# A change to a kernel

A Trainium2 kernel in raw Bass. Each change is traced through the code before it is run; then its result is given, and at the end why.

## The inputs

From the reference program:

~~~python
kernel_name = 'mk_gnn_preln_d2_gnn_r8_6b074a'
~~~

The reference program's inputs, by name, type and shape:

~~~text
x: float32 [1250, 512]
src: int32 [21250]
dst: int32 [21250]
edge_attr_128: float32 [21250, 128]
L0_gnn_Wl0: float32 [512, 512]
L0_gnn_bl0: float32 [512]
L0_gnn_Wr0: float32 [512, 512]
L0_gnn_Wl1: float32 [512, 512]
L0_gnn_bl1: float32 [512]
L0_gnn_Wr1: float32 [512, 512]
L1_gnn_W1: float32 [512, 640]
L1_gnn_b1: float32 [512]
L1_gnn_W2: float32 [512, 512]
L1_gnn_b2: float32 [512]
L1_gnn_W_ih: float32 [1536, 512]
L1_gnn_W_hh: float32 [1536, 512]
L1_gnn_b_ih: float32 [1536]
L1_gnn_b_hh: float32 [1536]
L1_gnn_gamma: float32 [512]
L1_gnn_beta: float32 [512]
L1_gnn_run_mean: float32 [512]
L1_gnn_run_var: float32 [512]
~~~

## The kernel

This version passes the check below. Parts that the changes do not touch are left out, as marked.

~~~python
import concourse.bass as bass
from concourse import mybir
from contextlib import ExitStack
P = 128
N = 1250
D = 512
ED = 128
E = 21250
NT = -(-N // P)
NP = NT * P
LAST = N - (NT - 1) * P
KC = D // P
ET = -(-E // P)
FULL = E // P
TAIL = E - FULL * P
U = 3
TC = 172
ROWS2 = ET - P
EPS = 1e-5
# ... lines 20 to 33 stand in the diff
EB = 4
MB = 3
JOBS = []
for _c in range(NT):
    if _c < 2 * KC:
# ... lines 39 to 69 left out
def build_gnn(nc, x, src, dst, edge_attr, Wl0, bl0, Wr0, Wl1, bl1, Wr1, W1, b1, W2, b2, W_ih, W_hh,
              b_ih, b_hh, gamma, beta, run_mean, run_var, out, p_table, h_stash, xh_stash):
    f32, f32r, f16, i32 = mybir.dt.float32, mybir.dt.float32r, mybir.dt.float16, mybir.dt.int32
    ALU, ACT, AX = mybir.AluOpType, mybir.ActivationFunctionType, mybir.AxisListType
    weight_rows = {"Wl0": Wl0, "Wr0": Wr0, "Wl1": Wl1, "Wr1": Wr1, "W1a": W1, "W2": W2}
    for g, gate in enumerate("rzn"):
        weight_rows["ih_" + gate] = W_ih[g * D:(g + 1) * D, :]
        weight_rows["hh_" + gate] = W_hh[g * D:(g + 1) * D, :]
    with ExitStack() as ctx:
        KB = 1024
        top = [nc.sbuf_base + (-nc.sbuf_base) % 32]
        def region(nbytes):
            at = top[0]
# ... lines 83 to 85 left out
        class Part:
            def __init__(self, start, nbytes):
                self.at, self.end = start, start + nbytes
# ... lines 89 to 97 left out
        def part(nbytes):
            return Part(region(nbytes), nbytes)
        misc = part(13 * KB + KB // 4)
        ident = misc("ident", [P, P], f32)
        iota = misc("iota", [P, P], f32)
# ... lines 103 to 109 stand in the diff
        mv = misc("mv", [P, NT, 2], f32)
        ln = misc("ln", [P, 6, NT], f32)
        rstd = misc("rstd", [P, NT], f32)
        shift = misc("shift", [P, NT], f32)
        w1b_at = misc.at
        W1b_hi = misc("W1b_hi", [P, D], f32r)
        W1b_lo = misc("W1b_lo", [P, D], f32r)
        W1b_done = Part(w1b_at, 4 * KB)
# ... lines 118 to 127 stand in the diff
        feat = part(40 * KB)
        feat_at = feat.at
        hT_hi = feat("hT_hi", [P, NT, D], f32r)
        hT_lo = feat("hT_lo", [P, NT, D], f32r)
        x1 = Part(feat_at, 20 * KB)("x1", [P, NT, D], f32)
# ... lines 133 to 140 left out
        AT = sage("AT", [P, NT, NP], f32)
# ... lines 142 to 152 left out
        rows = Part(big, 50 * KB)
        dst_i = rows("dst_i", [P, 2, P], i32)
        src_i = rows("src_i", [P, 2, P], i32)
        real_i = rows("real_i", [P, P], i32)
        dst_f = rows("dst_f", [P, 2, P], f32)
        src_f = rows("src_f", [P, 2, P], f32)
        real_f = rows("real_f", [P, P], f32)
        ends = rows("ends", [P, 4], f32)
# ... lines 161 to 168 stand in the diff
        chunk_lo = rows("chunk_lo", [16, 1], f32)
        chunk_hi = rows("chunk_hi", [16, 1], f32)
        reach = rows("reach", [16, 4], f32)
        line = rows("line", [1, 8, 32], f32)
        line_i = rows("line_i", [1, 2, 32], i32)
        def inside(at, nbytes):
            return Part(big + int(at * KB), int(nbytes * KB))
        before = inside(0, 20)
# ... lines 177 to 183 stand in the diff
        eaT_hi = [edge(f"eaT_hi{j}", [P, 4 * P], f32r) for j in range(2)]
# ... lines 185 to 193 stand in the diff
        RT_lo = inside(0, 20)("RT_lo", [P, KC, NP], f32r)
        RT_hi = inside(46, 20)("RT_hi", [P, KC, NP], f32r)
        in_ta = inside(20, 4)
        ta = [in_ta(f"ta{j}", [P, D], f32) for j in range(2)]
        gru = inside(24, 22)
# ... lines 199 to 207 left out
        gathered = [in_xs(f"gathered{j}", [P, 2 * D], f32) for j in range(GB)]
# ... lines 209 to 219 left out
        bias = part(10 * KB)
# ... lines 221 to 229 left out
        ps = ctx.enter_context(nc.psum_tensor("ps", [P, 8 * D], f32))
        bank = [ps[:, b * D:(b + 1) * D] for b in range(8)]
        psA = [ps[:, 0:3 * D], ps[:, 3 * D:6 * D]]
        psT = [bank[6], bank[7]]
        psQ = [ps[:, 0:2 * D], ps[:, 2 * D:4 * D]]
        names = """idx_zero idx_loaded x_loaded const ends_made tables ends_bcast tile_tables
            reach_made reach_T tab_ready tab2_ready hot_ready hot_used counts_done counts_out ln_stats ln_sqrt ln_ready
# ... lines 237 to 252 stand in the diff
        block = ctx.enter_context(nc.Block())
        class Visits:
            def __init__(self, eng):
                self.eng, self.base, self.at = eng, [], []
            def load(self, c):
                if not self.at:
                    self.at.append(self.eng.value_load(tab[0:1, 16:17], min_val=1, max_val=700))
                while len(self.base) <= c:
                    k = len(self.base)
                    self.base.append(self.eng.value_load(tab[0:1, k:k + 1], min_val=-U * 700, max_val=ET))
                    self.at.append(self.eng.value_load(tab[0:1, 17 + k:18 + k], min_val=2, max_val=700))
            def of(self, c):
                self.load(c)
                return self.base[c], self.at[c], self.at[c + 1]
# ... lines 267 to 283 stand in the diff
            for t, a in ((dst_i, dst), (src_i, src)):
                sp.dma_start(t[:, 0, :], a[0:P * P].rearrange("(t p) -> t p", p=P)).then_inc(S["idx_loaded"], 16)
                sp.dma_start(t[0:FULL - P, 1, :], a[P * P:FULL * P].rearrange("(t p) -> t p", p=P))\
                  .then_inc(S["idx_loaded"], 16)
            sp.dma_start(dst_i[FULL - P:FULL - P + 1, 1, P - TAIL:P], dst[FULL * P:E].unsqueeze(0))\
              .then_inc(S["idx_loaded"], 16)
            sp.dma_start(src_i[FULL - P:FULL - P + 1, 1, :], src[E - P:E].unsqueeze(0)).then_inc(S["idx_loaded"], 16)
            sp.dma_start(real_i[0:FULL - P, :], dst[P * P:FULL * P].rearrange("(t p) -> t p", p=P))\
              .then_inc(S["idx_loaded"], 16)
            sp.dma_start(real_i[FULL - P:FULL - P + 1, :], dst[E - P:E].unsqueeze(0)).then_inc(S["idx_loaded"], 16)
            def stage_weights(w):
                if STAGED.index(w):
                    sp.wait_ge(S["tr_pe"], LAST_JOB[STAGED[STAGED.index(w) - 1]] + 1)
                rows_of = weight_rows[w]
                sp.dma_start(stage[:, :, 0:rows_of.shape[1]], rows_of.rearrange("(b p) k -> p b k", p=P))\
                  .then_inc(S["staged"], 16)
            sp.wait_ge(S["idx_loaded"], 16 * 8)
            stage_weights("Wl0")
            sp.wait_ge(S["x_loaded"], 32)
            for t, a in ((bl0_b, bl0), (bl1_b, bl1), (b1_b, b1), (G_b, run_var), (B_b, beta),
                         (za[0], gamma), (za[1], run_mean)):
                sp.dma_start(t[:, :], a.partition_broadcast(P)).then_inc(S["bias_loaded"], 16)
# ... lines 306 to 309 left out
            stage_weights("W2")
            sp.wait_ge(S["x1_made"], NT)
            for t, a in ((br_b, b_ih[0:D]), (bz_b, b_ih[D:2 * D]), (za[0], b_hh[0:D]), (za[1], b_hh[D:2 * D])):
                sp.dma_start(t[:, :], a.partition_broadcast(P)).then_inc(S["gate_bias"], 16)
            stage_weights("hh_r")
# ... lines 315 to 338 stand in the diff
            for w in ("ih_n", "hh_n", "ih_z", "hh_z"):
                stage_weights(w)
            for n in range(NT):
                size = P if n < NT - 1 else LAST
                if n >= 2:
                    sp.wait_ge(S["z_diff"], n - 1)
                else:
                    sp.wait_ge(S["n_made"], NT - 1 + n)
                sp.dma_start(te[n % 2][:, :], h_stash[:, n, :]).then_inc(h_loaded[n % 2], 16)
                if n >= 2:
                    sp.wait_ge(S["z_out"], n - 1)
                sp.dma_start(tf[n % 2][:, :], xh_stash[:, n, :]).then_inc(xh_loaded[n % 2], 16)
                if n >= 1:
                    sp.wait_ge(S["z_out"], n)
                    sp.dma_start(out[(n - 1) * P:n * P, :], tc[(n - 1) % 2][:, :])\
                      .then_inc(out_stored[(n - 1) % 2], 16)
            sp.wait_ge(S["z_out"], NT)
            sp.dma_start(out[(NT - 1) * P:N, :], tc[(NT - 1) % 2][0:LAST, :]).then_inc(out_stored[(NT - 1) % 2], 16)
            for j in range(2):
                sp.wait_ge(out_stored[j], 16 * (NT // 2))
        @block.gpsimd
        def _(pool):
            chain = [0]
            def link(ins):
                chain[0] += 1
                ins.then_inc(S["pool_chain"], 1)
                pool.wait_ge(S["pool_chain"], chain[0])
# ... lines 366 to 368 left out
            link(pool.affine_select(out=ident[:, :], in_=ident[:, :], compare_op=ALU.not_equal, fill=1.0,
                                    base=0, pattern=[[-1, P]], channel_multiplier=1))
# ... lines 371 to 380 left out
            pool.iota(iota16[:, :], pattern=[[1, NP]], base=0, channel_multiplier=0,
                      allow_small_or_imprecise_dtypes=True)
            pool.iota(iota[:, :], pattern=[[1, P]], base=0, channel_multiplier=0,
                      allow_small_or_imprecise_dtypes=True)
            pool.iota(window[:, :], pattern=[[P, NW]], base=0, channel_multiplier=0,
# ... lines 386 to 393 stand in the diff
                pool.tensor_tensor(xt[:, n, :], x1[:, n, :], h2[:, n, :], ALU.add).then_inc(S["xh_made"], 1)
            pool.memset(Racc[:, :, :], 0.0).then_inc(S["racc_zero"], 1)
# ... lines 396 to 427 stand in the diff
                pool.wait_ge(S["n_hn"], n + 1)
                pool.tensor_tensor(ta[n % 2][:, :], ta[n % 2][:, :], rn[:, n, :], ALU.mult).then_inc(S["n_mul"], 1)
                pool.wait_ge(S["n_mul"], n + 1)
                pool.tensor_tensor(ta[n % 2][:, :], ta[n % 2][:, :], bin_b[:, :], ALU.add).then_inc(S["n_bias"], 1)
            for n in range(NT):
# ... lines 433 to 439 left out
                pool.tensor_tensor(tf[n % 2][:, :], tf[n % 2][:, :], B_b[:, :], ALU.add).then_inc(S["z_base"], 1)
        @block.scalar
        def _(act):
# ... lines 443 to 476 left out
            def make_h(c):
# ... lines 478 to 481 left out
                act.activation(ht[c % 2][:, :], xt[:, c, :], ACT.Relu, bias=shift[:, c:c + 1],
                               scale=rstd[:, c:c + 1]).then_inc(S["h_made"], 1)
# ... lines 484 to 486 left out
            for c in range(NT):
                visits.load(c)
                act.wait_ge(S["counts_done"], c + 1)
                counts = psA[c % 2][:, 0:NP].rearrange("p (s d) -> p s d", s=NT)
# ... lines 491 to 514 left out
            for n in range(NT):
# ... lines 516 to 520 left out
                act.activation(ht[n % 2][:, :], za[n % 2][:, :], ACT.Relu).then_inc(S["g_made"], 1)
# ... lines 522 to 543 left out
            act.wait_ge(S["sv_done"], 2 * NT)
            def make_h2(n):
                act.activation(h2[:, n, :], x1[:, n, :], ACT.Relu, bias=shift[:, n:n + 1],
                               scale=rstd[:, n:n + 1]).then_inc(S["h2_made"], 1)
# ... lines 548 to 556 stand in the diff
                act.activation(eaT_hi[q % 2][:, 0:w], psT[q % 2][:, 0:w], ACT.Copy).then_inc(S["ea_hi"], 1)
            def relu_messages(n):
# ... lines 559 to 575 stand in the diff
                if g >= 2:
                    act.wait_ge(S["R_T"], g - 1)
                act.activation(Rtmp[g % 2][:, :], bank[4], ACT.Copy).then_inc(S["R_out"], 1)
            make_h2(0)
# ... lines 580 to 592 left out
                act.dma_start(h_stash[:, n, :], h2[:, n, :]).then_inc(S["h_stored"], 16)
                if n >= 2:
                    store_p(n - 2)
            store_p(NT - 2)
# ... lines 597 to 627 stand in the diff
                act.activation(RT_hi[:, 2 * half:2 * half + 2, nb * D:nb * D + w],
                               Racc[:, 2 * half:2 * half + 2, nb * D:nb * D + w], ACT.Copy).then_inc(S["RT_hi"], 1)
            for i in range(3 * KC):
                nb, oc = i // KC, i % KC
                act.wait_ge(S["agg_f"], i + 1)
                act.wait_ge(S["agg_done"], KC * (nb + 1))
                w = min(D, NP - nb * D)
                act.activation(RT_hi[:, oc, nb * D:nb * D + w], ta[i % 2][:, 0:w], ACT.Copy).then_inc(S["agg_hi"], 1)
                if i == 3:
                    act.wait_ge(S["RT_lo"], 6)
# ... lines 638 to 661 left out
        def _(dve):
            chain = [0]
            def link(ins):
                chain[0] += 1
                ins.then_inc(S["dve_chain"], 1)
                dve.wait_ge(S["dve_chain"], chain[0])
# ... lines 668 to 700 left out
            dve.tensor_copy(srcF[:, :], psT[0][:, 256:256 + TC]).then_inc(S["tile_tables"], 1)
# ... lines 702 to 717 left out
            dve.scalar_tensor_tensor(tab[0:1, 0:NT], line[0:1, 4, 15:15 + NT], -float(U), line[0:1, 0, 0:NT],
                                     ALU.mult, ALU.add).then_inc(S["tab_ready"], 1)
            link(dve.tensor_scalar(base_b[:, :], gends[:, 0, :], float(BASE_MAX), None, ALU.min))
            link(dve.tensor_tensor(gends[:, 2, :], gends[:, 1, :], base_b[:, :], ALU.subtract))
# ... lines 722 to 739 stand in the diff
            def ln_finish(k):
                a, b = LN_CHUNKS[k]
                dve.wait_ge(S["ln_sqrt"], k + 1)
                link(dve.reciprocal(ln[:, 2, a:b], ln[:, 1, a:b]))
# ... lines 744 to 749 left out
            def lo_part(name, k):
# ... lines 751 to 759 left out
                dve.tensor_tensor(lo, i, hi.bitcast(f32), ALU.subtract).then_inc(S["tr_lo"], 1)
# ... lines 761 to 764 left out
            for c in range(NT):
                base, v0, v1 = visits.of(c)
# ... lines 767 to 842 left out
            for n in range(NT):
# ... lines 844 to 848 left out
                if n < NT - 1:
                    last = stats(n)
                if n < KC:
                    lo_part("W1a", n)
                if n == KC:
                    lo_part("W1b", 0)
                if n == NT - 3:
# ... lines 856 to 887 stand in the diff
                dve.tensor_scalar(diag[c % 2][:, :], ident[:, :], cnt[:, c:c + 1], None, ALU.mult)\
                   .then_inc(S["diag_made"], 1)
            def cntb_copy(q):
                w = min(D, NP - q * D)
                dve.wait_ge(S["cntb_done"], min(NT, KC * (q + 1)))
                dve.tensor_copy(cntb[:, q * D:q * D + w], bank[(3, 4, 2)[q]][:, 0:w]).then_inc(S["cntb_out"], 1)
            lo_part("h2", 0)
            lo_part("h2", 1)
            dve.memset(ones_f[:, :], 1.0).then_inc(S["diag_made"], 1)
# ... lines 897 to 900 left out
            for n in range(NT):
# ... lines 902 to 910 left out
                dve.tensor_tensor(va[n % 2][:, :], bank[n % 2], b1_b[:, :], ALU.add).then_inc(S["p_made"], 1)
                if n == KC:
                    dve.wait_ge(S["gate_bias"], 64)
                    dve.tensor_tensor(br_b[:, :], br_b[:, :], za[0][:, :], ALU.add)
                    link(dve.tensor_tensor(bz_b[:, :], bz_b[:, :], za[1][:, :], ALU.add))
                    cntb_copy(0)
                if n == 2 * KC:
                    cntb_copy(1)
# ... lines 919 to 960 stand in the diff
                dve.wait_ge(S["RT_hi"], i + 1)
                dve.tensor_tensor(RT_lo[:, 2 * half:2 * half + 2, nb * D:nb * D + w],
                                  Racc[:, 2 * half:2 * half + 2, nb * D:nb * D + w],
                                  RT_hi[:, 2 * half:2 * half + 2, nb * D:nb * D + w].bitcast(f32), ALU.subtract)\
                   .then_inc(S["RT_lo"], 1)
            def agg_lo(i):
                nb, oc = i // KC, i % KC
                w = min(D, NP - nb * D)
                dve.wait_ge(S["agg_hi"], i + 1)
                dve.tensor_tensor(RT_lo[:, oc, nb * D:nb * D + w], ta[i % 2][:, 0:w],
                                  RT_hi[:, oc, nb * D:nb * D + w].bitcast(f32), ALU.subtract)\
                   .then_inc(S["agg_lo"], 1)
            for i in range(3 * KC):
                nb, oc = i // KC, i % KC
                w = min(D, NP - nb * D)
                dve.wait_ge(S["agg_done"], i + 1)
                if i >= 2:
                    dve.wait_ge(S["agg_lo"], i - 1)
                dve.scalar_tensor_tensor(ta[i % 2][:, 0:w], cntb[:, nb * D:nb * D + w], b2col[:, oc:oc + 1],
                                         bank[2 + i % 4][:, 0:w], ALU.mult, ALU.add).then_inc(S["agg_f"], 1)
# ... lines 981 to 1037 left out
        def _(pe):
# ... lines 1039 to 1041 left out
            for q, (lo, hi) in enumerate(((0, 2), (1, 3))):
                pe.matmul(psT[1][:, q * 256:q * 256 + P], ends_w[:, lo, :], ident[:, :], start=True, stop=True)
                last = pe.matmul(psT[1][:, q * 256 + P:q * 256 + ET], ends_w[0:ROWS2, hi, :],
                                 ident[0:ROWS2, 0:ROWS2], start=True, stop=True)
            last.then_inc(S["ends_bcast"], 1)
            for q, rows_f in enumerate((dst_f, src_f)):
                pe.transpose(psT[0][:, q * 256:q * 256 + P], rows_f[:, 0, :], ident[:, :])
                last = pe.transpose(psT[0][:, q * 256 + P:q * 256 + TC], rows_f[0:two, 1, :], ident[0:two, 0:two])
# ... lines 1050 to 1053 left out
            def job(name, k):
# ... lines 1055 to 1059 left out
                for b in range(KC):
# ... lines 1061 to 1068 left out
                    last = pe.transpose(psT[j % 2][:, b * P:(b + 1) * P], i, ident[:, :])
                last.then_inc(S["tr_pe"], 1)
            def product(o, lhs, rhs, start=True, stop=True):
                for kc in range(KC):
                    for p, (a, b) in enumerate(((0, 0), (0, 1), (1, 0))):
                        last = pe.matmul(o, lhs[a](kc), rhs[b](kc), start=start and kc == 0 and p == 0,
# ... lines 1075 to 1089 left out
            for c in range(NT):
                if c >= 2:
                    pe.wait_ge(S["counts_out"], c - 1)
                A = psA[c % 2]
                for q in range(3):
                    pe.matmul(A[:, q * D:(q + 1) * D], zeros16[:, 0:P], zeros16[:, :], start=True, stop=False)
                base, v0, v1 = visits.of(c)
# ... lines 1097 to 1104 left out
                for q in range(3):
                    last = pe.matmul(A[:, q * D:(q + 1) * D], zeros16[:, 0:P], zeros16[:, :], start=False, stop=True)
# ... lines 1107 to 1118 left out
            def product_sv(layer, n):
# ... lines 1120 to 1129 left out
                with pe.If(exact > 0):
                    for s in range(NT):
                        last = pe.matmul(o, AT[:, s, n * P:(n + 1) * P], u_all[:, s, :],
                                         start=s == 0, stop=s == NT - 1)
                    last.then_inc(S["sv_done"], 1)
                with pe.Else():
                    for s in range(NT):
                        pe.matmul(o, AT_r[:, s, n * P:(n + 1) * P], u_hi[:, s, :], start=s == 0, stop=False)
                        last = pe.matmul(o, AT_r[:, s, n * P:(n + 1) * P], u_lo[:, s, :],
# ... lines 1139 to 1167 left out
            def transpose_edges(q):
                pairs = range(2 * q, min(2 * q + 2, NPAIR))
                for n in pairs:
                    pe.wait_ge(ea_loaded[n % EB], 16 * (n // EB + 1))
# ... lines 1172 to 1178 stand in the diff
            def multiply_edges(n):
                q = n // 2
                hi, lo = (t[q % 2][:, n % 2 * 2 * P:(n % 2 + 1) * 2 * P] for t in (eaT_hi, eaT_lo))
# ... lines 1182 to 1188 stand in the diff
                    last = pe.matmul(o, lo[:, e], W1b_hi[:, :], start=False, stop=True)
# ... lines 1190 to 1211 stand in the diff
                if g:
                    pe.wait_ge(S["R_added"], g)
# ... lines 1214 to 1222 stand in the diff
            job_h2(0)
            for n in range(NT):
                if n + 1 < NT:
                    job_h2(n + 1)
# ... lines 1227 to 1229 left out
                if n >= 2:
                    pe.wait_ge(S["p_made"], n - 1)
                product(bank[n % 2], nodes(hT, n), weights("W1a")).then_inc(S["p_done"], 1)
                pe.wait_ge(S["diag_made"], n + 2)
                pe.matmul(bank[(3, 4, 2)[n // KC]][:, (n % KC) * P:(n % KC + 1) * P], ones_f[:, :],
                          diag[n % 2][:, :], start=True, stop=True).then_inc(S["cntb_done"], 1)
# ... lines 1236 to 1284 stand in the diff
                state_part(1, kc)
            w2 = slot[SLOT["W2"]]
            for i in range(3 * KC):
                nb, oc = i // KC, i % KC
                w = min(D, NP - nb * D)
                if i >= 4:
                    pe.wait_ge(S["agg_f"], i - 3)
                for kc in range(KC):
                    if oc == 0 and kc % 2 == 0:
                        pe.wait_ge(S["RT_lo"], 2 * nb + kc // 2 + 1)
                    for p, (a, b) in enumerate(((0, 0), (0, 1), (1, 0))):
                        last = pe.matmul(bank[2 + i % 4][:, 0:w], w2[a][:, kc, oc * P:(oc + 1) * P],
                                         RT[b][:, kc, nb * D:nb * D + w], start=kc == 0 and p == 0,
                                         stop=kc == KC - 1 and p == 2)
                last.then_inc(S["agg_done"], 1)
# ... lines 1300 to 1305 left out
            pe.wait_ge(S["tr_lo"], LAST_JOB["ih_r"] + 1)
            pe.wait_ge(S["agg_f"], 3 * KC)
            pe.wait_ge(S["agg_lo"], 3 * KC)
# ... lines 1309 to 1359 left out
    args.append(nc.dram_tensor("p_table", (NP, D), f32, kind="Internal").ap())
# ... lines 1361 to 1365 left out
~~~

## The check

Each version is built for the chip and then run in the instruction-level simulator with its race detector on. The run must end, and the outputs must be finite and agree with the reference within bounds. A version can fail by a data race, a semaphore race, a deadlock, NaN or inf, wrong values, a read of memory that it has not written, or a refusal by the build. The simulator fills memory that was never written with NaN and refuses most reads of bytes that still belong to an earlier tile. The race detector takes semaphore waits and drains, with what follows from them, as order. Queue order serves between TensorE's matmuls and transposes, except in the row-tile case below; on another engine it does not order a compute instruction's write after an earlier compute instruction's read, whatever the distance. It also counts as data races, when nothing orders them, two engines on one PSUM bank and 32-partition quadrant, reads included; two matmuls from different row tiles of one tiling mode into one bank and quadrant; and two Pool instructions in which different Q7 cores both read or both write the same 16 partitions, the cores being counted from each operand's start partition. A wait on an engine's compute instruction covers its earlier compute instructions. Most reads of SBUF or PSUM bytes last written under another tensor's name are refused, padding included.

## Change 1, to the kernel above

~~~diff
--- before.py
+++ after.py
@@ -20,14 +20,13 @@
 NG = 14
 GT = 12
 GP = GT // 2
-NPAIR = (ET - 1) // 2
+NPAIR = -(-ET // 2)
 NQUAD = -(-NPAIR // 2)
 PAIRS_OF = [min(GP, NPAIR - g * GP) for g in range(NG)]
-WHOLE = 2
-def whole(n):
-    return n % GP == WHOLE
-def parted(n):
-    return sum(not whole(i) for i in range(n))
+def tiles_of(n):
+    return min(2, ET - 2 * n)
+def gathers_of(b):
+    return sum(16 * tiles_of(n) for n in range(b, NPAIR, GB))
 BASE_MAX = NP - P
 NW = 10
 GB = 5
@@ -103,7 +102,6 @@
         srcI = misc("srcI", [P, TC], i32)
         dstF = misc("dstF", [P, TC], f32)
         tab = misc("tab", [1, 32], i32)
-        ea_row = misc("ea_row", [1, TC], i32)
         cnt = misc("cnt", [P, NT], f32)
         rcnt = misc("rcnt", [P, NT], f32)
         bn6 = misc("bn6", [P, NT, 6], f32)
@@ -118,10 +116,9 @@
         bin_b = W1b_done("bin_b", [P, D], f32)
         bhn_b = W1b_done("bhn_b", [P, D], f32)
         b2col = misc("b2col", [P, KC], f32)
-        idx = misc("idx", [P, 1], i32)
         base_b = misc("base_b", [P, NG], f32)
         dstR = misc("dstR", [P, NG * GT], f32)
-        dstX = misc("dstX", [P, ET], f32)
+        keys = misc("keys", [P, NG * GT], f32)
         window = misc("window", [P, NW], f32)
         tab2 = misc("tab2", [1, 32], i32)
         sums = misc("sums", [P, 3, NT], f32)
@@ -161,8 +158,7 @@
         ends_w = rows("ends_w", [P, 4, P], f32)
         gends = rows("gends", [P, 4, NG], f32)
         gline = rows("gline", [P, 4], f32)
-        gkey = rows("gkey", [P, NG * GT], f32)
-        last_base = rows("last_base", [P, 1], f32)
+        from_b = rows("from_b", [P, NG], f32)
         span = rows("span", [16, 8, ET], f32)
         tile_no = rows("tile_no", [16, ET], f32)
         tile_up = rows("tile_up", [16, ET], f32)
@@ -177,7 +173,6 @@
         h2 = before("h2", [P, NT, D], f32)
         m_hi = [inside(8 * j, 4)(f"m_hi{j}", [P, 2 * D], f32r) for j in range(MB)]
         m_lo = [inside(8 * j + 4, 4)(f"m_lo{j}", [P, 2 * D], f32r) for j in range(MB)]
-        m_all = [inside(8 * j, 4)(f"m_all{j}", [P, 2 * D], f32) for j in range(MB)]
         Racc = inside(24, 22)("Racc", [P, KC, NP], f32)
         edge = inside(44, 26)
         ea = [edge(f"ea{j}", [P, 2, ED], f32) for j in range(EB)]
@@ -185,9 +180,6 @@
         eaT_lo = [edge(f"eaT_lo{j}", [P, 4 * P], f32r) for j in range(2)]
         hot = [edge(f"hot{j}", [P, 2 * P], f32r) for j in range(MB)]
         apart = edge("apart", [P, 2 * P], f32)
-        x_ea = edge("x_ea", [P, ED], f32)
-        x_eaT_hi = edge("x_eaT_hi", [P, P], f32r)
-        x_eaT_lo = edge("x_eaT_lo", [P, P], f32r)
         Rtmp = [edge(f"Rtmp{j}", [P, D], f32) for j in range(2)]
         ones_f = edge("ones_f", [P, P], f32)
         diag = [edge(f"diag{j}", [P, P], f32) for j in range(2)]
@@ -237,16 +229,17 @@
             h_made staged tr_pe tr_hi tr_lo u_done u_out sv_done z_made g_made x1_made
             h2_made p_done p_made xh_made h_stored xh_stored bias_loaded bias_sqrt
             u_lo u_whole sums_made
-            ea_T ea_hi ea_lo q_done q_used m_hi m_lo apart_made hot_made summed racc_zero
-            R_out R_T R_added RT_hi RT_lo diag_made cntb_done cntb_out agg_done agg_f agg_hi agg_lo
-            x_ea x_idx x_gathered x_T x_hi x_lo x_q x_add x_m_hi x_m_lo x_hot x_summed x_R_out x_R_T x_R_added x_over
+            racc_zero passed gate again R_all RT_hi RT_lo diag_made cntb_done cntb_out agg_done agg_f agg_hi agg_lo
             r_done r_sum r_made n_done n_hn n_mul n_bias n_sum n_made z_done z_sum z_gate z_diff z_mul
-            z_base z_out dve_chain pool_chain gate gate_bias n_bias_loaded""".split()
+            z_base z_out dve_chain pool_chain gate_bias n_bias_loaded""".split()
         S = {n: ctx.enter_context(nc.semaphore("s_" + n)) for n in names}
+        of_edges = "keys_made ea_T ea_hi ea_lo q_done q_used m_hi m_lo apart_made hot_made summed R_out R_T R_added".split()
+        S.update((n, ctx.enter_context(nc.semaphore("s_" + n))) for n in of_edges)
+        ea_loaded = [ctx.enter_context(nc.semaphore(f"s_ea_loaded{j}")) for j in range(EB)]
+        p_gathered = [ctx.enter_context(nc.semaphore(f"s_p_gathered{j}")) for j in range(GB)]
         x_again = [ctx.enter_context(nc.semaphore(f"s_x_again{j}")) for j in range(2)]
         p_stored = [ctx.enter_context(nc.semaphore(f"s_p_stored{j}")) for j in range(2)]
-        ea_loaded = [ctx.enter_context(nc.semaphore(f"s_ea_loaded{j}")) for j in range(EB)]
-        p_gathered = [ctx.enter_context(nc.semaphore(f"s_p_gathered{j}")) for j in range(GB)]
+        edge_range = range(S[of_edges[0]].num, ea_loaded[EB - 1].num + 1)
         h_loaded = [ctx.enter_context(nc.semaphore(f"s_h_loaded{j}")) for j in range(2)]
         xh_loaded = [ctx.enter_context(nc.semaphore(f"s_xh_loaded{j}")) for j in range(2)]
         out_stored = [ctx.enter_context(nc.semaphore(f"s_out_stored{j}")) for j in range(2)]
@@ -267,17 +260,9 @@
         def first_tile(eng, v, base):
             return nc.s_assert_within(eng.snap(v * U + base), 0, TC - U,
                                       skip_runtime_bounds_check_because="the tile tables bound the visits")
-        class Rest:
-            def __init__(self, eng):
-                self.eng = eng
-                eng.wait_ge(S["tab2_ready"], 1)
-                self.windows = eng.value_load(tab2[0:1, 0:1], min_val=1, max_val=NW)
-                self.tiles = eng.value_load(tab2[0:1, 1:2], min_val=1, max_val=ET)
-            def tile(self, i):
-                return nc.s_assert_within(self.eng.snap(i * -1 + (ET - 1)), 0, ET - 1,
-                                          skip_runtime_bounds_check_because="the loop counts the tiles")
-        XM, XG = MB - 1, GB - 1
-        XT, XQ, XR = bank[5], bank[2], bank[3]
+        def passes(eng):
+            eng.wait_ge(S["tab2_ready"], 1)
+            return eng.value_load(tab2[0:1, 0:1], min_val=1, max_val=NW)
         @block.sync
         def _(sp):
             sp.wait_ge(S["idx_zero"], 2)
@@ -315,24 +300,18 @@
             for n in range(NT):
                 sp.wait_ge(S["xh_made"], n + 1)
                 sp.dma_start(xh_stash[:, n, :], xt[:, n, :]).then_inc(S["xh_stored"], 16)
-            def load_edges(n):
-                sp.dma_start(ea[n % EB][:, :, :], edge_attr[2 * n * P:2 * (n + 1) * P, :].rearrange("(j p) k -> p j k", p=P))\
-                  .then_inc(ea_loaded[n % EB], 16)
-            for n in range(EB):
-                load_edges(n)
-            rest = Rest(sp)
-            with sp.Fori(0, rest.windows) as w:
-                with sp.Fori(0, rest.tiles) as i:
-                    t = rest.tile(i)
-                    row = sp.value_load(ea_row[0:1, bass.ds(t, 1)], min_val=0, max_val=E - P)
-                    sp.wait_ge(S["x_T"], w * ET + i + 1)
-                    sp.sem_inc(S["gate"], 1)
-                    sp.dma_start(x_ea[:, :], edge_attr[bass.ds(row, P), :]).then_inc(S["x_ea"], 16)
-            for n in range(EB, NPAIR):
-                sp.wait_ge(S["ea_T"], (n - EB) // 2 + 1)
-                load_edges(n)
-                if n == EB + 1:
-                    stage_weights("ih_r")
+            with sp.Fori(0, passes(sp)) as w:
+                sp.wait_ge(S["again"], w + 1)
+                sp.sem_inc(S["gate"], 1)
+                for n in range(NPAIR):
+                    if n >= EB:
+                        sp.wait_ge(S["ea_T"], (n - EB) // 2 + 1)
+                    j = tiles_of(n)
+                    e = min(2 * n * P, E - j * P)
+                    sp.dma_start(ea[n % EB][:, 0:j, :], edge_attr[e:e + j * P, :].rearrange("(j p) k -> p j k", p=P))\
+                      .then_inc(ea_loaded[n % EB], 16)
+                sp.sem_inc(S["passed"], 1)
+            stage_weights("ih_r")
             sp.wait_ge(S["RT_lo"], 6)
             for t, a in ((bin_b, b_ih[2 * D:3 * D]), (bhn_b, b_hh[2 * D:3 * D])):
                 sp.dma_start(t[:, :], a.partition_broadcast(P)).then_inc(S["n_bias_loaded"], 16)
@@ -386,8 +365,6 @@
                       allow_small_or_imprecise_dtypes=True)
             pool.memset(ones16[:, :], 1.0)
             pool.memset(zeros16[:, :], 0.0).then_inc(S["const"], 1)
-            link(pool.iota(ea_row[:, :], pattern=[[P, TC]], base=0, channel_multiplier=0))
-            link(pool.tensor_scalar(ea_row[:, :], ea_row[:, :], E - P, None, ALU.min))
             for n in range(NT):
                 pool.wait_ge(S["h2_made"], n + 1)
                 pool.wait_ge(S["x1_made"], n + 1)
@@ -396,32 +373,21 @@
             pool.wait_ge(S["xh_stored"], 16 * NT)
             pool.wait_ge(p_stored[0], 16 * (NT // 2))
             pool.wait_ge(p_stored[1], 16 * (NT // 2))
-            rest = Rest(pool)
-            with pool.Fori(0, rest.windows) as w:
-                with pool.Fori(0, rest.tiles) as i:
-                    v = w * ET + i
-                    pool.wait_ge(S["x_summed"], v + 1)
-                    pool.sem_inc(S["gate"], 1)
-                    t = rest.tile(i)
-                    pool.tensor_copy(idx[:, :], srcI[:, bass.ds(t, 1)]).then_inc(S["x_idx"], 1)
-                    pool.wait_ge(S["x_idx"], v + 1)
-                    pool.sem_inc(S["gate"], 1)
-                    pool.indirect_dma_start(
-                        out=gathered[XG][:, 0:D], out_offset=None, in_=p_table[:, :],
-                        in_offset=bass.IndirectOffsetOnAxis(ap=idx[:, 0:1], axis=0)).then_inc(S["x_gathered"], 16)
-            for n in range(NPAIR):
-                b = n % GB
-                if n == XG:
-                    pool.wait_ge(S["x_over"], 1)
-                if n >= GB and whole(n - GB):
-                    pool.wait_ge(S["m_hi"], n - GB + 1)
-                elif n >= GB:
-                    pool.wait_ge(S["m_lo"], parted(n - GB + 1))
-                for j in range(2):
-                    pool.indirect_dma_start(
-                        out=gathered[b][:, j * D:(j + 1) * D], out_offset=None, in_=p_table[:, :],
-                        in_offset=bass.IndirectOffsetOnAxis(ap=srcI[:, 2 * n + j:2 * n + j + 1], axis=0))\
-                        .then_inc(p_gathered[b], 16)
+            pool.sem_inc(S["again"], 1)
+            with pool.Fori(0, passes(pool)) as w:
+                for n in range(NPAIR):
+                    b = n % GB
+                    if n >= GB:
+                        pool.wait_ge(S["m_lo"], n - GB + 1)
+                    for j in range(tiles_of(n)):
+                        pool.indirect_dma_start(
+                            out=gathered[b][:, j * D:(j + 1) * D], out_offset=None, in_=p_table[:, :],
+                            in_offset=bass.IndirectOffsetOnAxis(ap=srcI[:, 2 * n + j:2 * n + j + 1], axis=0))\
+                            .then_inc(p_gathered[b], 16)
+                pool.wait_ge(S["passed"], w * 4 + 4)
+                pool.sem_inc(S["gate"], 1)
+                pool.sem_clear(edge_range)
+                pool.sem_inc(S["again"], 1)
             pool.wait_ge(S["xh_stored"], 16 * NT)
             pool.wait_ge(S["n_bias_loaded"], 32)
             for n in range(NT):
@@ -548,9 +514,8 @@
             def store_p(n):
                 act.wait_ge(S["p_made"], n + 1)
                 act.dma_start(p_table[n * P:(n + 1) * P, :], va[n % 2][:, :]).then_inc(p_stored[n % 2], 16)
-            act.wait_ge(S["tab2_ready"], 1)
             def hi_of_edges(q):
-                w = P * min(4, 2 * (NPAIR - 2 * q))
+                w = P * min(4, ET - 4 * q)
                 act.wait_ge(S["ea_T"], q + 1)
                 if q >= 2:
                     act.wait_ge(S["q_done"], 2 * q - 2)
@@ -559,17 +524,18 @@
                 act.wait_ge(S["q_used"], n + 1)
                 if n >= MB:
                     act.wait_ge(S["summed"], n - MB + 1)
-                o = (m_all if whole(n) else m_hi)[n % MB]
-                act.activation(o[:, :], gathered[n % GB][:, :], ACT.Relu).then_inc(S["m_hi"], 1)
+                w = D * tiles_of(n)
+                act.activation(m_hi[n % MB][:, 0:w], gathered[n % GB][:, 0:w], ACT.Relu).then_inc(S["m_hi"], 1)
             def distances(n):
                 if n:
                     act.wait_ge(S["hot_made"], n)
-                for j in range(2):
+                for j in range(tiles_of(n)):
                     act.activation(apart[:, j * P:(j + 1) * P], iota[:, :], ACT.Abs,
                                    bias=dstR[:, 2 * n + j:2 * n + j + 1], scale=-1.0).then_inc(S["apart_made"], 1)
             def one_hot(n):
-                act.wait_ge(S["apart_made"], 2 * (n + 1))
-                act.activation(hot[n % MB][:, :], apart[:, :], ACT.Relu, bias=1.0, scale=-1.0)\
+                act.wait_ge(S["apart_made"], min(2 * (n + 1), ET))
+                w = P * tiles_of(n)
+                act.activation(hot[n % MB][:, 0:w], apart[:, 0:w], ACT.Relu, bias=1.0, scale=-1.0)\
                    .then_inc(S["hot_made"], 1)
             def take_window(g):
                 act.wait_ge(S["summed"], min(GP * (g + 1), NPAIR))
@@ -597,31 +563,25 @@
             store_p(NT - 1)
             for n in range(KC):
                 hi_part("hh_r", n)
-            hi_of_edges(0)
-            hi_of_edges(1)
             act.wait_ge(S["h_stored"], 16 * NT)
-            rest = Rest(act)
-            with act.Fori(0, rest.windows) as w:
-                with act.Fori(0, rest.tiles) as i:
-                    v = w * ET + i
-                    act.wait_ge(S["x_T"], v + 2)
-                    act.activation(x_eaT_hi[:, :], XT[:, 0:P], ACT.Copy).then_inc(S["x_hi"], 1)
-                    act.wait_ge(S["x_add"], v + 1)
-                    act.activation(m_hi[XM][:, 0:D], gathered[XG][:, 0:D], ACT.Relu).then_inc(S["x_m_hi"], 1)
-                    act.wait_ge(S["x_summed"], v + 2)
-                    act.activation(Rtmp[1][:, :], XR, ACT.Copy).then_inc(S["x_R_out"], 1)
-            for n in range(NPAIR):
-                if n >= GP + 2 and (n - 2) % GP == 0:
-                    take_window((n - 2) // GP - 1)
-                if n % 2 and (n + 3) // 2 < NQUAD:
-                    hi_of_edges((n + 3) // 2)
-                if n == 0:
-                    act.wait_ge(S["x_over"], 1)
-                distances(n)
-                relu_messages(n)
-                one_hot(n)
-            take_window(NG - 1)
-            act.wait_ge(S["R_added"], NG)
+            windows = passes(act)
+            with act.Fori(0, windows) as w:
+                act.wait_ge(S["again"], w + 1)
+                act.sem_inc(S["gate"], 1)
+                hi_of_edges(0)
+                hi_of_edges(1)
+                act.wait_ge(S["keys_made"], 1)
+                for n in range(NPAIR):
+                    if n >= GP + 2 and (n - 2) % GP == 0:
+                        take_window((n - 2) // GP - 1)
+                    if n % 2 and (n + 3) // 2 < NQUAD:
+                        hi_of_edges((n + 3) // 2)
+                    distances(n)
+                    relu_messages(n)
+                    one_hot(n)
+                take_window(NG - 1)
+                act.sem_inc(S["passed"], 1)
+            act.wait_ge(S["R_all"], windows)
             for i in range(6):
                 nb, half = i // 2, i % 2
                 w = min(D, NP - nb * D)
@@ -722,18 +682,13 @@
             link(dve.tensor_reduce(gline[:, 0:1], gends[:, 2, :], AX.X, ALU.max))
             link(dve.tensor_scalar(gline[:, 1:2], gline[:, 0:1], float(P - 1), None, ALU.is_le))
             dve.tensor_scalar(tab2[0:1, 0:1], gline[0:1, 1:2], float(1 - NW), float(NW), ALU.mult, ALU.add)
-            dve.tensor_scalar(tab2[0:1, 1:2], gline[0:1, 1:2], float(1 - ET), float(ET), ALU.mult, ALU.add)
-            dve.tensor_copy(tab2[0:1, 2:2 + NG], base_b[0:1, :])
-            link(dve.tensor_tensor(last_base[:, :], base_b[:, NG - 1:NG], gline[:, 1:2], ALU.mult))
+            link(dve.tensor_scalar(from_b[:, :], base_b[:, :], gline[:, 1:2], None, ALU.mult))
+            dve.tensor_copy(tab2[0:1, 2:2 + NG], from_b[0:1, :])
             dve.wait_ge(S["const"], 2)
-            dve.tensor_copy(tab2[0:1, 16:16 + NW], window[0:1, :])
-            link(dve.tensor_tensor(gkey[:, :].rearrange("p (g t) -> p g t", t=GT),
-                                   dstF[:, 0:NG * GT].rearrange("p (g t) -> p g t", t=GT),
-                                   base_b[:, :].unsqueeze(2).to_broadcast([P, NG, GT]), ALU.subtract))
-            dve.tensor_copy(tab2[0:1, 16:17], last_base[0:1, :])
-            dve.tensor_scalar(dstX[:, :], dstF[:, 0:ET], last_base[:, 0:1], None, ALU.subtract)
-            link(dve.tensor_scalar(dstR[:, :], gkey[:, :], 1.0, gline[:, 1:2], ALU.add, ALU.mult))
-            dve.tensor_scalar(dstR[:, :], dstR[:, :], 1.0, None, ALU.subtract).then_inc(S["tab2_ready"], 1)
+            dve.tensor_tensor(keys[:, :].rearrange("p (g t) -> p g t", t=GT),
+                              dstF[:, 0:NG * GT].rearrange("p (g t) -> p g t", t=GT),
+                              from_b[:, :].unsqueeze(2).to_broadcast([P, NG, GT]), ALU.subtract)\
+               .then_inc(S["tab2_ready"], 1)
             def ln_begin(k):
                 a, b = LN_CHUNKS[k]
                 dve.tensor_scalar(ln[:, 0, a:b], mv[:, a:b, 1], EPS, None, ALU.add).then_inc(S["ln_stats"], 1)
@@ -856,32 +811,37 @@
                     link(last)
                     ln_begin(1)
                     ln_finish(1)
-            dve.wait_ge(S["tab2_ready"], 1)
             def lo_of_edges(q):
-                w = P * min(4, 2 * (NPAIR - 2 * q))
+                w = P * min(4, ET - 4 * q)
                 dve.wait_ge(S["ea_hi"], q + 1)
                 if q >= 2:
                     dve.wait_ge(S["q_done"], 2 * q - 2)
                 dve.tensor_tensor(eaT_lo[q % 2][:, 0:w], psT[q % 2][:, 0:w], eaT_hi[q % 2][:, 0:w].bitcast(f32),
                                   ALU.subtract).then_inc(S["ea_lo"], 1)
-            def add_gathered(n):
+            def add_gathered(n, w):
                 dve.wait_ge(S["q_done"], n + 1)
-                dve.wait_ge(p_gathered[n % GB], 32 * (n // GB + 1))
-                dve.tensor_tensor(gathered[n % GB][:, :], psQ[n % 2], gathered[n % GB][:, :], ALU.add)\
+                dve.wait_ge(p_gathered[n % GB], w * gathers_of(n % GB) + 32 * (n // GB) + 16 * tiles_of(n))
+                k = D * tiles_of(n)
+                dve.tensor_tensor(gathered[n % GB][:, 0:k], psQ[n % 2][:, 0:k], gathered[n % GB][:, 0:k], ALU.add)\
                    .then_inc(S["q_used"], 1)
             def lo_of_messages(n):
                 dve.wait_ge(S["m_hi"], n + 1)
                 if n >= MB:
                     dve.wait_ge(S["summed"], n - MB + 1)
-                dve.scalar_tensor_tensor(m_lo[n % MB][:, :], gathered[n % GB][:, :], 0.0, m_hi[n % MB][:, :].bitcast(f32),
+                w = D * tiles_of(n)
+                dve.scalar_tensor_tensor(m_lo[n % MB][:, 0:w], gathered[n % GB][:, 0:w], 0.0,
+                                         m_hi[n % MB][:, 0:w].bitcast(f32),
                                          ALU.max, ALU.subtract).then_inc(S["m_lo"], 1)
-            def add_window(g):
+            def add_window(g, w):
                 base = dve.value_load(tab2[0:1, 2 + g:3 + g], min_val=0, max_val=BASE_MAX)
+                base = nc.s_assert_within(dve.snap(base + w * P), 0, BASE_MAX,
+                                          skip_runtime_bounds_check_because="either is zero")
                 dve.wait_ge(S["R_T"], g + 1)
                 if g:
                     dve.wait_ge(S["R_added"], g)
                 o = Racc[:, :, bass.ds(base, P)]
-                dve.tensor_tensor(o, bank[5].rearrange("p (k n) -> p k n", k=KC), o, ALU.add).then_inc(S["R_added"], 1)
+                dve.tensor_tensor(o, bank[5].rearrange("p (k n) -> p k n", k=KC), o, ALU.add)\
+                   .then_inc(S["R_added" if g < NG - 1 else "R_all"], 1)
             def diagonal(c):
                 if c >= 2:
                     dve.wait_ge(S["cntb_done"], c - 1)
@@ -919,42 +879,27 @@
             cntb_copy(2)
             for k in range(KC):
                 lo_part("hh_r", k)
-            lo_of_edges(0)
-            lo_of_edges(1)
-            rest = Rest(dve)
+            windows = passes(dve)
             dve.wait_ge(S["racc_zero"], 1)
-            with dve.Fori(0, rest.windows) as w:
-                at = dve.value_load(tab2[0:1, bass.ds(dve.snap(w + 16), 1)], min_val=0, max_val=BASE_MAX)
-                with dve.Fori(0, rest.tiles) as i:
-                    v = w * ET + i
-                    t = rest.tile(i)
-                    dve.tensor_scalar(hot[XM][:, 0:P], iota[:, :], window[:, bass.ds(w, 1)], dstX[:, bass.ds(t, 1)],
-                                      ALU.add, ALU.is_equal).then_inc(S["x_hot"], 1)
-                    dve.wait_ge(S["x_hi"], v + 1)
-                    dve.tensor_tensor(x_eaT_lo[:, :], XT[:, 0:P], x_eaT_hi[:, :].bitcast(f32),
-                                      ALU.subtract).then_inc(S["x_lo"], 1)
-                    dve.wait_ge(S["x_q"], v + 1)
-                    dve.wait_ge(S["x_gathered"], v * 16 + 16)
-                    dve.tensor_tensor(gathered[XG][:, 0:D], XQ, gathered[XG][:, 0:D], ALU.add).then_inc(S["x_add"], 1)
-                    dve.wait_ge(S["x_m_hi"], v + 1)
-                    dve.scalar_tensor_tensor(m_lo[XM][:, 0:D], gathered[XG][:, 0:D], 0.0, m_hi[XM][:, 0:D].bitcast(f32),
-                                             ALU.max, ALU.subtract).then_inc(S["x_m_lo"], 1)
-                    dve.wait_ge(S["x_R_T"], v + 1)
-                    o = Racc[:, :, bass.ds(at, P)]
-                    dve.tensor_tensor(o, XR.rearrange("p (k n) -> p k n", k=KC), o, ALU.add)\
-                       .then_inc(S["x_R_added"], 1)
-                    dve.wait_ge(S["x_R_added"], v + 2)
-            dve.drain().then_inc(S["x_over"], 1)
-            for n in range(NPAIR):
-                add_gathered(n)
-                if n and not whole(n - 1):
-                    lo_of_messages(n - 1)
-                if n % 2 and (n + 3) // 2 < NQUAD:
-                    lo_of_edges((n + 3) // 2)
-                if n >= GP + 2 and (n - 2) % GP == 0:
-                    add_window((n - 2) // GP - 1)
-            lo_of_messages(NPAIR - 1)
-            add_window(NG - 1)
+            with dve.Fori(0, windows) as w:
+                dve.wait_ge(S["again"], w + 1)
+                dve.sem_inc(S["gate"], 1)
+                dve.tensor_scalar(dstR[:, :], keys[:, :], window[:, bass.ds(w, 1)], None, ALU.subtract)\
+                   .then_inc(S["keys_made"], 1)
+                lo_of_edges(0)
+                lo_of_edges(1)
+                for n in range(NPAIR):
+                    add_gathered(n, w)
+                    if n:
+                        lo_of_messages(n - 1)
+                    if n % 2 and (n + 3) // 2 < NQUAD:
+                        lo_of_edges((n + 3) // 2)
+                    if n >= GP + 2 and (n - 2) % GP == 0:
+                        add_window((n - 2) // GP - 1, w)
+                lo_of_messages(NPAIR - 1)
+                add_window(NG - 1, w)
+                dve.wait_ge(S["R_all"], w + 1)
+                dve.sem_inc(S["passed"], 1)
             for i in range(6):
                 nb, half = i // 2, i % 2
                 w = min(D, NP - nb * D)
@@ -1172,7 +1117,7 @@
                 if q >= 2:
                     pe.wait_ge(S["ea_lo"], q - 1)
                 for n in pairs:
-                    for j in range(2):
+                    for j in range(tiles_of(n)):
                         k = 2 * (n % 2) + j
                         last = pe.transpose(psT[q % 2][:, k * P:(k + 1) * P], ea[n % EB][:, j, :], ident[:, :])
                 last.then_inc(S["ea_T"], 1)
@@ -1182,7 +1127,7 @@
                 pe.wait_ge(S["ea_lo"], q + 1)
                 if n >= 2:
                     pe.wait_ge(S["q_used"], n - 1)
-                for j in range(2):
+                for j in range(tiles_of(n)):
                     o, e = psQ[n % 2][:, j * D:(j + 1) * D], slice(j * P, (j + 1) * P)
                     pe.matmul(o, hi[:, e], W1b_hi[:, :], start=True, stop=False)
                     pe.matmul(o, hi[:, e], W1b_lo[:, :], start=False, stop=False)
@@ -1190,22 +1135,15 @@
                 last.then_inc(S["q_done"], 1)
             def sum_messages(n):
                 g, i = n // GP, n % GP
-                if whole(n):
-                    pe.wait_ge(S["m_hi"], n + 1)
-                else:
-                    pe.wait_ge(S["m_lo"], parted(n + 1))
+                pe.wait_ge(S["m_lo"], n + 1)
                 pe.wait_ge(S["hot_made"], n + 1)
                 if i == 0 and g:
                     pe.wait_ge(S["R_out"], g)
-                for j in range(2):
+                for j in range(tiles_of(n)):
                     h = hot[n % MB][:, j * P:(j + 1) * P]
-                    if whole(n):
-                        last = pe.matmul(bank[4], h.bitcast(f32), m_all[n % MB][:, j * D:(j + 1) * D],
-                                         start=False, stop=False)
-                        continue
                     pe.matmul(bank[4], h, m_hi[n % MB][:, j * D:(j + 1) * D], start=i == 0 and j == 0, stop=False)
                     last = pe.matmul(bank[4], h, m_lo[n % MB][:, j * D:(j + 1) * D],
-                                     start=False, stop=i == PAIRS_OF[g] - 1 and j == 1)
+                                     start=False, stop=i == PAIRS_OF[g] - 1 and j == tiles_of(n) - 1)
                 last.then_inc(S["summed"], 1)
             def turn_window(g):
                 pe.wait_ge(S["R_out"], g + 1)
@@ -1214,9 +1152,6 @@
                 for b in range(KC):
                     last = pe.transpose(bank[5][:, b * P:(b + 1) * P], Rtmp[g % 2][:, b * P:(b + 1) * P], ident[:, :])
                 last.then_inc(S["R_T"], 1)
-            pe.sem_inc(S["x_T"], 1)
-            pe.sem_inc(S["x_summed"], 1)
-            pe.sem_inc(S["x_R_added"], 1)
             def job_h2(n):
                 pe.wait_ge(S["h2_made"], n + 1)
                 job("h2", n)
@@ -1236,49 +1171,34 @@
             for k in range(KC):
                 job("hh_r", k)
             pe.wait_ge(S["tr_lo"], LAST_JOB["hh_r"] + 1)
-            transpose_edges(0)
-            transpose_edges(1)
-            pe.wait_ge(S["p_made"], NT)
-            pe.wait_ge(S["cntb_out"], 3)
-            multiply_edges(0)
-            rest = Rest(pe)
-            with pe.Fori(0, rest.windows) as w:
-                with pe.Fori(0, rest.tiles) as i:
-                    v = w * ET + i
-                    pe.wait_ge(S["x_ea"], v * 16 + 16)
-                    pe.transpose(XT[:, 0:P], x_ea[:, :], ident[:, :]).then_inc(S["x_T"], 1)
-                    pe.wait_ge(S["x_lo"], v + 1)
-                    pe.matmul(XQ, x_eaT_hi[:, :], W1b_hi[:, :], start=True, stop=False)
-                    pe.matmul(XQ, x_eaT_hi[:, :], W1b_lo[:, :], start=False, stop=False)
-                    pe.matmul(XQ, x_eaT_lo[:, :], W1b_hi[:, :], start=False, stop=True).then_inc(S["x_q"], 1)
-                    pe.wait_ge(S["x_m_lo"], v + 1)
-                    pe.wait_ge(S["x_R_added"], v + 1)
-                    pe.matmul(XR, hot[XM][:, 0:P], m_hi[XM][:, 0:D], start=True, stop=False)
-                    pe.matmul(XR, hot[XM][:, 0:P], m_lo[XM][:, 0:D], start=False, stop=True).then_inc(S["x_summed"], 1)
-                    pe.wait_ge(S["x_R_out"], v + 1)
-                    for b in range(KC):
-                        last = pe.transpose(XR[:, b * P:(b + 1) * P], Rtmp[1][:, b * P:(b + 1) * P], ident[:, :])
-                    last.then_inc(S["x_R_T"], 1)
-            pe.wait_ge(S["x_over"], 1)
-            for n in range(NPAIR):
-                if n % 2 and (n + 3) // 2 < NQUAD:
-                    transpose_edges((n + 3) // 2)
-                if n + 1 < NPAIR:
-                    multiply_edges(n + 1)
-                if n >= GP + 2 and (n - 2) % GP == 0:
-                    turn_window((n - 2) // GP - 1)
-                if n >= 2:
-                    sum_messages(n - 2)
-            sum_messages(NPAIR - 2)
-            sum_messages(NPAIR - 1)
             def state_part(n, kc):
                 for p, (a, b) in enumerate(((0, 0), (0, 1), (1, 0))):
                     pe.matmul(bank[n % 2], nodes(hT, n)[a](kc), weights("hh_r")[b](kc),
                               start=kc == 0 and p == 0, stop=False)
-            pe.wait_ge(S["q_used"], NPAIR)
+            pe.wait_ge(S["p_made"], NT)
+            pe.wait_ge(S["cntb_out"], 3)
             pe.wait_ge(S["tr_lo"], LAST_JOB["hh_r"] + 1)
-            state_part(0, 0)
-            turn_window(NG - 1)
+            with pe.Fori(0, passes(pe)) as w:
+                pe.wait_ge(S["again"], w + 1)
+                pe.sem_inc(S["gate"], 1)
+                transpose_edges(0)
+                transpose_edges(1)
+                multiply_edges(0)
+                for n in range(NPAIR):
+                    if n % 2 and (n + 3) // 2 < NQUAD:
+                        transpose_edges((n + 3) // 2)
+                    if n + 1 < NPAIR:
+                        multiply_edges(n + 1)
+                    if n >= GP + 2 and (n - 2) % GP == 0:
+                        turn_window((n - 2) // GP - 1)
+                    if n >= 2:
+                        sum_messages(n - 2)
+                sum_messages(NPAIR - 2)
+                sum_messages(NPAIR - 1)
+                pe.wait_ge(S["q_used"], NPAIR)
+                state_part(0, 0)
+                turn_window(NG - 1)
+                pe.sem_inc(S["passed"], 1)
             for kc in range(1, KC):
                 state_part(0, kc)
             for kc in range(KC):
~~~

### Trace

1. The hunks, in order.
 - Constants: `NPAIR` becomes 84 and `whole`/`parted` give way to `tiles_of`/`gathers_of`.
 - Tensors: `ea_row`, `idx`, `dstX`, `gkey`, `last_base`, `m_all` and the `x_*` edge tiles go. `keys` (misc) and `from_b` (rows) come.
 - Semaphores: the `x_*` names go. `passed`, `again`, `R_all`, `keys_made` come, with a contiguous `edge_range` over 14 names plus `ea_loaded`.
 - `Rest` becomes `passes`.
 - SP: edge loads move into a `Fori`, and `stage_weights("ih_r")` follows it.
 - Pool: gathers move into the `Fori`, with a clear at the end.
 - ACT, DVE and PE: the one-tile loop is removed and the pair loop is wrapped in `Fori`. Bank 0 gets `state_part(0, 0)` inside the loop.

2. Shapes. ET = 167, so NPAIR = 84, NQUAD = 42, and 14 groups of 6 pairs make 84. `tiles_of(83)` = 1.
 - SP for n=83: `min(2 * n * P, E - j * P)` = min(21248, 21122) = 21122, rows 21122..21249, in bounds. This matches `src[E - P:E]` and the two real destinations in lanes 126 and 127.
 - Quad 41: `w = P * min(4, ET - 4 * q)` = 384. PE transposes k=0,1 for n=82 and k=2 for n=83. `multiply_edges(83)` reads columns 256:384. Every column read is written.
 - Message width at n=83 is 512 on `gathered`, `m_hi`, `m_lo`, and `hot` is 128 wide. The unwritten half is never read.
 - PSUM stop: i=5, j=0 equals `tiles_of(n) - 1`. Closed.

3. Do the counted waits fit one tile at n=83?
 - `p_gathered[3]`: pairs 3, 8, ..., 83 are 17 pairs, giving 16·32+16 = 528 per pass. The wait is w·528 + 32·16 + 16 = 528 at w=0 and 1056 at w=1. For n=82, slot 2, it is 17·32 = 544, equal to `gathers_of(2)`.
 - `apart_made` totals 167 and the last wait is `min(168, 167)`.
 - `ea_loaded`: 84/4 = 21 loads per slot, last wait 336. All fit.

4. Table arithmetic. `from_b` is base_b times the flag `gline[:, 1:2]`, and `link` orders it before its copy and before `keys`. `keys` reads dstF columns 0:168, which were read before too. `tab2_ready` is on `keys`, the last DVE instruction, so a wait on it covers the `tab2` writes.
 - Flag 1: one pass, `window[0]` = 0, dstR = dst − base, add at base.
 - Flag 0: ten passes, from_b = 0, dstR = dst − 128w, add at 128w ≤ 1152 = BASE_MAX.
 - Can the padding lanes match? The fill of `dst_i` is left out. The former tile-166 path compared the same dstF against the same windows and bases, so the fill must miss them there too. The values are whole numbers, so `Relu(1 - |d|)` is 0 or 1.

5. New tensors. `dstR` is written only by DVE in the loop. ACT waits `keys_made` 1 before `distances(0)`. DVE waits `tab2_ready` in `passes(dve)`, so `keys` is safe on its own engine. `window` comes from Pool before `const`, and DVE keeps `dve.wait_ge(S["const"], 2)`. Space: misc loses 688+4+668+padding and gains 672. The edge part shrinks by 1.5 KiB, moving only Rtmp, ones_f and diag lower; Racc ends at 44, below the part. Closed.

6. First trips. Pool raises `again` to 1 after `xh_stored` 160 and both `p_stored` 80; ACT issues the last store before waiting on `again`, so there is no cycle.
 - SP loads n=0..3; n=4 and 5 wait `ea_T` 1.
 - PE transposes quads 0 and 1, then `multiply_edges(0)` waits `ea_lo` 1. ACT makes hi 0 and 1, then waits `keys_made`, which DVE raised first. DVE makes lo 0 and 1.
 - n=1: PE's transpose 2 waits `ea_lo` 1. ACT's hi 2 waits `ea_T` 3 and `q_done` 2, and PE has passed both. DVE does `add_gathered(1)`, `lo_of_messages(0)` and lo 2 in that order.
 - n=5, Pool waits `m_lo` 1, which follows DVE's add and ACT's relu of pair 0.

7. Middle trip n=8. ACT's `take_window(0)` waits `summed` 6, given by PE's `sum_messages(5)` at n=7. PE's `multiply_edges(9)` waits `q_used` 8, and `turn_window(0)` waits `R_out` 1. `sum_messages(6)` then restarts bank 4 after `R_out`. No cycle.

8. Last trip. n=79 transposes quad 41. `sum_messages(83)` waits `m_lo` 84, then `take_window(13)` waits `summed` 84 and `turn_window(13)` waits `R_out` 14 and `R_added` 13. DVE's window 13 also waits `R_added` 13 and increments `R_all`. R_added ends at 13 and nobody asks for 14.

9. Is every cleared semaphore quiet when Pool clears? Pool waits `passed` ≥ 4w+4, one from each of SP, ACT, DVE, PE. The Trainium skill's PSUM page says a sequencer-only increment may fire before earlier engine work completes, so ACT's `passed` does not prove its R_out copy done. PE waits R_out 14 before its own `passed`. PE's last transposes raise R_T 14, waited by DVE, and DVE waits `R_all` w+1 before `passed`. The others: ea_T 42 by ACT, ea_hi 42 by DVE, ea_lo 42 by PE, q_done 84 by DVE, q_used 84, m_lo 84 and hot_made 84 by PE, m_hi 84 by DVE, apart_made 167 and summed 84 by ACT, R_added 13 by DVE, keys_made by ACT, ea_loaded by PE. All final counts are consumed before `passed`. Pool's own `m_lo` waits precede the clear. `passed` cannot reach 4w+4 early, since no engine starts pass w+1 before the next `again`.

10. Does the range match the numbers? `of_edges` and `ea_loaded` are created consecutively, and `p_gathered`, which must survive, comes after. Numbers ascending by creation are the builder's matter and are not printed.

11. Does a new pass overwrite live data? Waits such as `if n >= MB` vanish for the first trips. By step 9 all readers of m, hot, Rtmp, psT, psQ and banks 4 and 5 precede `again`. Bank 0 holds `state_part(0, 0)`; on the chip a later pass overwrites it from the same engine and repeats that part. The last pass leaves kc=0 intact for kc=1..3.

12. Can message writes meet h2 in bytes 0..20 KiB? `m_hi[0]` follows `h_stored` 160 and `q_used` 1; the latter follows the gathers, hence Pool's reads and `xh_stored`. PE's job reads precede `q_done`. Closed.

13. After the loop. ACT waits `R_all` = windows before reading Racc, and DVE waited for it inside. RT_hi over the edge tiles therefore follows all edge readers. Aggregation on banks 2..5 waits RT_lo. SP's `ih_r` staging waits only `tr_pe`, already given by hh_r. Every removed `x_over` wait and the initial x increments go with their users.

14. Weighing. No count, order or index fault was found. The riskiest new action is `pool.sem_clear(edge_range)`, closed by `pool.wait_ge(S["passed"], w * 4 + 4)` with PE's R_out wait and DVE's R_all wait. What remains open is the builder's numbering and register use for the extra snaps. A pass is forecast.

Verdict before the run: it passes the check (chance of passing: 80 in 100).

### Result

The version passed the check.

## Why change 1 passed

A near version failed with a semaphore race:

~~~text
SemaphoreRace: Pool (I-10463) drains, which waits for semaphore $195  to reach 512, the software DGE's count for the DMAs it queued on it, but the semaphore is at 0 after being decremented or cleared without a dma_reset: on hardware Pool is still waiting (dma_reset the semaphore before clearing it).
~~~

From that version to this one (the hunks that bear on the fault; 6 others are left out):

~~~diff
--- before.py
+++ after.py
@@ -26,4 +26,6 @@
 def tiles_of(n):
     return min(2, ET - 2 * n)
+def gathers_of(b):
+    return sum(16 * tiles_of(n) for n in range(b, NPAIR, GB))
 BASE_MAX = NP - P
 NW = 10
@@ -228,5 +230,5 @@
             h2_made p_done p_made xh_made h_stored xh_stored bias_loaded bias_sqrt
             u_lo u_whole sums_made
-            racc_zero again R_all RT_hi RT_lo diag_made cntb_done cntb_out agg_done agg_f agg_hi agg_lo
+            racc_zero passed gate again R_all RT_hi RT_lo diag_made cntb_done cntb_out agg_done agg_f agg_hi agg_lo
             r_done r_sum r_made n_done n_hn n_mul n_bias n_sum n_made z_done z_sum z_gate z_diff z_mul
             z_base z_out dve_chain pool_chain gate_bias n_bias_loaded""".split()
@@ -238,5 +240,5 @@
         x_again = [ctx.enter_context(nc.semaphore(f"s_x_again{j}")) for j in range(2)]
         p_stored = [ctx.enter_context(nc.semaphore(f"s_p_stored{j}")) for j in range(2)]
-        edge_range = range(S[of_edges[0]].num, p_gathered[GB - 1].num + 1)
+        edge_range = range(S[of_edges[0]].num, ea_loaded[EB - 1].num + 1)
         h_loaded = [ctx.enter_context(nc.semaphore(f"s_h_loaded{j}")) for j in range(2)]
         xh_loaded = [ctx.enter_context(nc.semaphore(f"s_xh_loaded{j}")) for j in range(2)]
@@ -381,5 +385,6 @@
                             in_offset=bass.IndirectOffsetOnAxis(ap=srcI[:, 2 * n + j:2 * n + j + 1], axis=0))\
                             .then_inc(p_gathered[b], 16)
-                pool.wait_ge(S["R_all"], w + 1)
+                pool.wait_ge(S["passed"], w * 4 + 4)
+                pool.sem_inc(S["gate"], 1)
                 pool.sem_clear(edge_range)
                 pool.sem_inc(S["again"], 1)
@@ -563,4 +568,5 @@
             with act.Fori(0, windows) as w:
                 act.wait_ge(S["again"], w + 1)
+                act.sem_inc(S["gate"], 1)
                 hi_of_edges(0)
                 hi_of_edges(1)
@@ -812,9 +819,9 @@
                 dve.tensor_tensor(eaT_lo[q % 2][:, 0:w], psT[q % 2][:, 0:w], eaT_hi[q % 2][:, 0:w].bitcast(f32),
                                   ALU.subtract).then_inc(S["ea_lo"], 1)
-            def add_gathered(n):
+            def add_gathered(n, w):
                 dve.wait_ge(S["q_done"], n + 1)
-                dve.wait_ge(p_gathered[n % GB], 32 * (n // GB) + 16 * tiles_of(n))
-                w = D * tiles_of(n)
-                dve.tensor_tensor(gathered[n % GB][:, 0:w], psQ[n % 2][:, 0:w], gathered[n % GB][:, 0:w], ALU.add)\
+                dve.wait_ge(p_gathered[n % GB], w * gathers_of(n % GB) + 32 * (n // GB) + 16 * tiles_of(n))
+                k = D * tiles_of(n)
+                dve.tensor_tensor(gathered[n % GB][:, 0:k], psQ[n % 2][:, 0:k], gathered[n % GB][:, 0:k], ALU.add)\
                    .then_inc(S["q_used"], 1)
             def lo_of_messages(n):
@@ -877,4 +884,5 @@
             with dve.Fori(0, windows) as w:
                 dve.wait_ge(S["again"], w + 1)
+                dve.sem_inc(S["gate"], 1)
                 dve.tensor_scalar(dstR[:, :], keys[:, :], window[:, bass.ds(w, 1)], None, ALU.subtract)\
                    .then_inc(S["keys_made"], 1)
@@ -1171,4 +1181,5 @@
             with pe.Fori(0, passes(pe)) as w:
                 pe.wait_ge(S["again"], w + 1)
+                pe.sem_inc(S["gate"], 1)
                 transpose_edges(0)
                 transpose_edges(1)
~~~

The place most likely to break is Pool's clear at the end of each pass, in `pool.sem_clear(edge_range)`. Two things keep it right.

First, its extent. `edge_range` ends at `ea_loaded[EB - 1].num + 1`, so the `p_gathered` semaphores, on which Pool's own software-DGE gathers count, are never cleared. They keep growing, and DVE waits `w * gathers_of(n % GB) + 32 * (n // GB) + 16 * tiles_of(n)`. The near version ended the range at `p_gathered[GB - 1].num + 1`. Its message says the drain waits for $195 to reach 512, the software DGE's count, while the semaphore is 0 after being decremented or cleared without a dma_reset; the clear is the one printed. Slot 4 holds pairs 4 to 79, 16 pairs of 32, which is 512, so $195 is likely `p_gathered[4]`. The rule comes from the message.

Second, its moment. The near version cleared after `pool.wait_ge(S["R_all"], w + 1)`. Now each of the other four engines increments `passed` after its last wait on a cleared semaphore, and Pool waits for `w * 4 + 4`. The printed message shows only the first fault; what the weaker wait alone would do was not run.

On a chip. No chip run of this version is shown, and a pass in the simulator leaves that open.

The trace in hindsight. The forecast was right. Step 9 decided the timing: four `passed` increments, each after that engine's last wait on a cleared semaphore. Step 10 noticed that `p_gathered` "must survive" but gave no reason; the message supplies it, the software DGE's outstanding count. Step 3's count for slot 3, 528 per pass, recounts correctly, and it is what makes survival workable.

Step 4 rested on the left-out fill of `dst_i`, and step 10 on the builder's numbering; the pass settles both for the simulated input. How many passes that input took is not printed, so the ten-window arithmetic may be not run.

To carry over. When a loop clears a range of semaphores, check that all their final counts are consumed and every waiter has passed its last wait first, that no engine starts the next pass before the clear, and that the range holds no semaphore on which software-DGE DMAs count unless it is reset for them.
